# A change to a kernel

A Trainium2 kernel in raw Bass. Each change is traced through the code before it is run; then its result is given, and at the end why.

## The inputs

From the reference program:

~~~python
kernel_name = 'mk_early_fusion_d2_tok_img768_r4_1cc73a'
~~~

The reference program's inputs, by name, type and shape:

~~~text
x: float32 [16, 3, 84, 84]
txt: float32 [16, 128, 192]
L0_tok_W: float32 [192, 3, 16, 16]
L0_tok_b: float32 [192]
L0_tok_alpha_w: float32 []
L0_tok_alpha_a: float32 []
L0_attn_W: float32 [4, 192, 192]
L0_attn_b: float32 [4, 192]
L0_attn_bn_gamma: float32 [4, 192]
L0_attn_bn_beta: float32 [4, 192]
L0_attn_bn_mean: float32 [4, 192]
L0_attn_bn_var: float32 [4, 192]
L0_ffn_phi: float32 [192, 32, 32]
L0_ffn_scale: float32 [1]
L0_ffn_w1: float32 [32, 192, 768]
L0_ffn_b1: float32 [32, 768]
L0_ffn_w2: float32 [32, 768, 192]
L0_ffn_b2: float32 [32, 192]
L1_attn_ln_w: float32 [192]
L1_attn_w_comp: float32 [192, 128]
L1_attn_w_qkv: float32 [128, 576]
L1_attn_w_reso: float32 [128, 48]
L1_attn_qn_w: float32 [16]
L1_attn_kn_w: float32 [16]
L1_attn_w_outgate: float32 [128, 192]
L1_attn_head_decay: float32 [12]
L1_attn_temperature: float32 [1]
L1_attn_w_proj: float32 [192, 192]
L1_attn_memn_w: float32 [192]
L1_attn_ffn_ln_w: float32 [192]
L1_attn_w1: float32 [192, 512]
L1_attn_w2: float32 [192, 512]
L1_attn_w3: float32 [512, 192]
L1_ffn_w_router: float32 [8, 192]
L1_ffn_expert_bias: float32 [8]
L1_ffn_Wg: float32 [8, 384, 192]
L1_ffn_Wu: float32 [8, 384, 192]
L1_ffn_Wd: float32 [8, 192, 384]
L1_ffn_sg: float32 [384, 192]
L1_ffn_su: float32 [384, 192]
L1_ffn_sd: float32 [192, 384]
~~~

## The kernel

This version passes the check below. Parts that the changes do not touch are left out, as marked.

~~~python
import concourse.bass as bass
from concourse import mybir
from contextlib import ExitStack
from dataclasses import dataclass
FP32 = mybir.dt.float32
F32R = mybir.dt.float32r
BF16 = mybir.dt.bfloat16
U32 = mybir.dt.uint32
I32 = mybir.dt.int32
ALU = mybir.AluOpType
ACT = mybir.ActivationFunctionType
AXX = mybir.AxisListType.X
B = 16
D = 192
DC = 96
NPATCH = 25
NTXT = 128
N = NPATCH + NTXT
# ... lines 19 to 26 left out
E1, F1 = 8, 384
ROUND = 1.5 * 2.0 ** 23
TM = 102
# ... lines 30 to 35 left out
HID = 512
HJ1 = HID // 128
TILE_AT = (NPATCH, 0)
# ... lines 39 to 42 left out
    def __init__(self, eng, sem, passed=None):
        self.eng, self.sem, self.base, self.n, self.passed = eng, sem, 0, 0, passed
# ... lines 45 to 51 left out
        self.before = self.n
        self.per_turn = per_turn
        self.base = self.before + i * per_turn
# ... lines 55 to 57 left out
        self.base = 0
        self.n = self.before + turns * self.per_turn
def phase_sems(ctx, nc, phase, names):
    sems = {name: nc.alloc_semaphore(name=f"{phase}_{name}") for name in names.split()}
    def clear():
        nc.clear_and_free_semaphores(list(sems.values()))
        nc.all_engine_barrier()
    ctx.callback(clear)
    return sems
# ... lines 67 to 80 left out
    def sb(name, shape, dt=FP32):
        return ctx.enter_context(nc.sbuf_tensor("pre_" + name, shape, dt))
    return Prepared(ident=sb("ident", [128, 128]), ones=sb("ones", [128, 128]), heads_mask=sb("heads_mask", [DC, DC]),
                    thr_c=sb("thr_c", [DC, 8]), thr_d=sb("thr_d", [DC, 6, DC]),
                    wrow=room[0:DC, 0:8 * D].rearrange("p (k d) -> p k d", k=8), phi=sb("phi", [128, 2, SLOTS]),
                    norm=sb("norm", [128, NG]), phins=sb("phins", [128, 3, SLOTS], F32R))
# ... lines 87 to 90 left out
        def sb(name, shape, dt=FP32):
            return ctx.enter_context(nc.sbuf_tensor("tok_" + name, shape, dt))
        at = 8 * D
        img = room[0:B * 5, at:at + 3 * PATCH * IMGW].rearrange("p (c i w) -> p c i w", c=3, i=PATCH)
        at += 3 * PATCH * IMGW
        sq = room[:, at:at + 2 * SLOTS].rearrange("p (c n) -> p c n", c=2)
# ... lines 97 to 109 left out
        scale = sb("scale", [128, 1])
        ident, ones, phi, norm, wrow, thr_d = pre.ident, pre.ones, pre.phi, pre.norm, pre.wrow, pre.thr_d
# ... lines 112 to 251 left out
        def sb(name, shape, dt=FP32):
            return ctx.enter_context(nc.sbuf_tensor("spk_" + name, shape, dt))
        ident, heads_mask, wrow, thr_c, thr_d = pre.ident, pre.heads_mask, pre.wrow, pre.thr_c, pre.thr_d
# ... lines 255 to 258 left out
        half = sb("half", [128, 2 * TILES])
# ... lines 260 to 495 left out
            def turn(i, u, k, middle, last):
                copy_yT(i)
                if last:
                    copy_xnT(i - 2)
# ... lines 500 to 585 left out
            def turn(i, u, k, middle, last):
                turn_y(i)
                if middle:
                    product_kv(i - 1)
                project_q(i)
                if middle:
                    attend(i - 1)
                project_kv(i, middle)
                if last:
                    turn_xn(i - 2, i + 1)
                if middle:
                    spikes(i - 1, i + 1)
# ... lines 598 to 606 left out
def dispatch(nc, t, psum, slotsT, pre):
# ... lines 608 to 610 left out
    with ExitStack() as ctx:
        def sb(name, shape, dt=FP32):
            return ctx.enter_context(nc.sbuf_tensor("dsp_" + name, shape, dt))
        ident, phins = pre.ident, pre.phins
# ... lines 615 to 622 left out
        top = sb("top", [128, 1])
# ... lines 624 to 779 left out
        def _(pe):
# ... lines 781 to 791 left out
            def slots(T, c):
# ... lines 793 to 800 left out
                for k in range(2):
                    at, dst = k * HALF, psum[0:D_ROWS[c], 4 + 2 * c + k, :]
# ... lines 803 to 824 left out
def soft_experts(nc, t, psum, slotsT):
    HJ = H0 // 128
    ROWS = B * S0
    with ExitStack() as ctx:
        def sb(name, shape, dt=FP32):
            return ctx.enter_context(nc.sbuf_tensor("exp_" + name, shape, dt))
        ident = sb("ident", [128, 128])
        b1rows = sb("b1rows", [DC, 2, 128])
        b1T = sb("b1T", [128, E0 * HJ])
        w1 = sb("w1", [128, 2, 2, H0])
        w1s = sb("w1s", [128, 3, H0], F32R)
        sls = sb("sls", [128, 2, 2, ROWS], F32R)
        w2 = sb("w2", [128, 2, HJ, D])
# ... lines 838 to 884 left out
            def turn(e, u, k, before):
                pool.wait_ge(s["o_ready0"], e + 1)
                pool.wait_ge(s["o_ready1"], e + 1)
                for q in range(4):
                    pool.dma_start(eo_view[q, bass.ds(e * S0, S0), :, :], eo[S0 * q:S0 * q + S0, u, :, :]).then_inc(stored[u], 16)
# ... lines 890 to 903 left out
            def turn(e, u, k, before):
                if not (isinstance(e, int) and e < 2):
                    act.wait_ge(s["o_ps"], 2 * e - 2)
                for j in range(HJ):
                    act.wait_ge(s["h_ps"], HJ * e + j + 1)
                    nc.scalar.activation(hT[:, u, j, :], psum[:, j, :], ACT.Gelu,
                                         bias=b1T[:, bass.ds(e * HJ + j, 1)]).then_inc(s["h_ready"], 1)
                if not (isinstance(e, int) and e == E0 - 1):
                    round_off(e + 1, 1 - u, k + u)
# ... lines 913 to 932 left out
            def turn(e, u, k, before):
                if not (isinstance(e, int) and e == E0 - 1):
                    rest(e + 1, 1 - u)
                if not (isinstance(e, int) and e == 0):
                    outputs(e - 1, 1 - u, before)
# ... lines 938 to 967 left out
            def turn(e, u, k, before):
                hidden(e, u, k)
                if not (isinstance(e, int) and e == 0):
                    output(e - 1, 1 - u, before)
# ... lines 972 to 982 left out
def combine(nc, t, psum, th, wgu, wdT, tc, vgate, decay, kept, stage_T):
    RESO = 4 * HEADS
    with ExitStack() as ctx:
        def sb(name, shape, dt=FP32):
            return ctx.enter_context(nc.sbuf_tensor("cmb_" + name, shape, dt))
        ident = tc.ident
        half = sb("half", [128, 2])
# ... lines 990 to 1001 left out
        xr = sb("xr", [128, 2, D])
# ... lines 1003 to 1013 stand in the diff
        def run(eng, turn):
            turn(0, 0, 0)
            turn(1, 1, 0)
            with eng.Fori(0, B // 2 - 2) as pair:
# ... lines 1018 to 1065 left out
        def _(pool):
# ... lines 1067 to 1074 left out
            for hg in range(HEADS // 4):
                for q in range(4):
                    at = (4 * hg + q) * DH
                    pool.dma_start(tc.memn[32 * q:32 * q + DH, hg:hg + 1], t["attn_memn_w"][at:at + DH].unsqueeze(1),
                                   allow_slow_non_contiguous=True).then_inc(s["proj_in"], 16)
            def fold():
                pool.wait_ge(s["proj_in"], 16 * 16)
                nc.gpsimd.tensor_tensor(tc.wproj[:, :, :], tc.wproj[:, :, :],
                                        tc.memn[:, :].unsqueeze(2).to_broadcast([128, HEADS // 4, D]), ALU.mult)
                pool.wait_ge(s["small_in"], 10 * 16)
# ... lines 1085 to 1099 stand in the diff
            ch = Chain(dve, s["chain"], s["passed"])
            gch = Chain(dve, s["gchain"])
            dve.wait_ge(s["consts_in"], 64)
            nc.vector.tensor_tensor(wcomp[:, :, :], wcomp[:, :, :], lnw[:, :].unsqueeze(2).to_broadcast([DC, 2, 128]),
# ... lines 1104 to 1107 left out
            nc.vector.tensor_scalar(tc.rate[:, :], tc.rate[:, :], 1e-5, 0.999, ALU.max, ALU.min).then_inc(s["rate_ready"], 1)
# ... lines 1109 to 1167 left out
        def _(act):
            def load_gu(e, n):
                rows = (t["ffn_Wg"], t["ffn_Wu"])[n][e, :, :].rearrange("(j p) d -> p j d", p=128)
# ... lines 1171 to 1183 left out
            def copy_d(e):
                act.wait_ge(s["wt_ps"], 3 * e + 1)
                nc.scalar.copy(wdT[:, bass.ds(e, 1), 0:2, :].rearrange("p x j d -> p (x j) d"), psum[:, 6, 0:2 * D].rearrange("p (j d) -> p j d", j=2))
                nc.scalar.copy(wdT[:, bass.ds(e, 1), 2, :].rearrange("p x d -> p (x d)"), psum[:, 7, 0:D]).then_inc(s["wt_out"], 1)
# ... lines 1188 to 1197 stand in the diff
            act.wait_ge(s["gates_in"], 48)
            nc.scalar.activation(tc.rate[:, :], tc.hd[:, :], ACT.Tanh, scale=0.5).then_inc(s["sig"], 1)
            act.wait_ge(s["rate_ready"], 1)
            nc.scalar.activation(tc.ln[:, :], tc.rate[:, :], ACT.Ln).then_inc(s["ln_ready"], 1)
            act.wait_ge(s["df_arg"], 1)
            nc.scalar.activation(decay[:, :, :], decay[:, :, :], ACT.Exp).then_inc(s["df_ready"], 1)
            def turn(b, u, k):
# ... lines 1205 to 1224 left out
                    if more:
                        load_gu(k + 1, 1)
# ... lines 1227 to 1232 stand in the diff
            def product(b, u, k, tile, groups):
                if tile == 0 and groups[0] == 0:
                    pe.wait_ge(s_in[u], LOADS * k + LOADS)
                    if not (isinstance(b, int) and b < 2):
# ... lines 1237 to 1243 left out
            def turned(b):
                pe.wait_ge(s["xr_ready"], b + 1)
                pe.wait_ge(s["xrT_ready"], b)
                for c in range(2):
                    for tile in range(2):
                        rows, at = TILE_ROWS[tile], TILE_AT[tile]
# ... lines 1250 to 1309 left out
class TemporalConstants:
# ... lines 1311 to 1314 left out
    sinw: object
    nw: object
    nwx: object
    wqkv: object
# ... lines 1319 to 1326 stand in the diff
    temp: object
    pos: object
    rate: object
    ln: object
# ... lines 1331 to 1335 left out
def temporal_constants(nc, ctx):
    NHG = HEADS // 4
    def sb(name, shape, dt=FP32):
        return ctx.enter_context(nc.sbuf_tensor("tc_" + name, shape, dt))
    return TemporalConstants(
# ... lines 1341 to 1347 stand in the diff
GATE_LINKS = 13
VALUE_LINKS = 2
def gate_arguments(nc, ch, tc, th, pair, arg_ready, done):
# ... lines 1351 to 1367 left out
def gate_results(nc, ch, tc, vgate, pair, gate_ready, done):
# ... lines 1369 to 1371 left out
    for tile in range(2):
        st = nc.vector.tensor_tensor(vgate[:, bass.ds(pair * 2, 2), tile, :],
                                     p.rearrange("p (b t) h -> p b t h", t=2)[:, :, tile, :],
# ... lines 1375 to 1381 stand in the diff
        def sb(name, shape, dt=FP32):
            return ctx.enter_context(nc.sbuf_tensor("dec_" + name, shape, dt))
        half = sb("half", [128, 2])
        ones = sb("ones", [128, 16])
        lat = sb("lat", [128, 2, N])
# ... lines 1387 to 1393 stand in the diff
        qa = sb("qa", [128, 2, QK])
        qb = sb("qb", [128, 2, QK])
# ... lines 1396 to 1403 stand in the diff
        ogt = sb("ogt", [128, 2, D])
        og = sb("og", [128, 2, 2, D])
        vg = sb("vg", [128, 2, HEADS, DH])
        vgb = sb("vgb", [128, 2, NHG, 4, 32])
        at_ = sb("at", [128, 4, NHG, 128])
# ... lines 1409 to 1413 left out
        part = sb("part", [16, 1])
        ro = sb("ro", [128, 2])
# ... lines 1416 to 1450 stand in the diff
            return isinstance(b, int) and b < 2
        def last(b):
            return isinstance(b, int) and b == B - 1
        @block.sync
        def _(sp):
            def load_lat(b, u):
                sp.dma_start(lat[:, u, :], t["lat_dram"][b, :, :]).then_inc(s_in[u], 16)
            def load_y(b, u):
                for tile in range(2):
                    sp.dma_start(y3[:, u, tile, :], t["y3_dram"][b, TILE_AT[tile]:TILE_AT[tile] + 128, :]).then_inc(y_in[u], 16)
            def load_h(b, u):
# ... lines 1462 to 1475 stand in the diff
                load_h(u, u)
            sp.wait_ge(s["blank_ready"], 3)
            sp.dma_start(sorted_rows(t).rearrange("(t p) w -> p t w", p=128),
                         blank[:, :].unsqueeze(1).to_broadcast([128, RT, ROWW])).then_inc(s["blanked"], 16)
            def step(b, u):
                sp.wait_ge(s["wl_ps"], 2 * b + 2)
# ... lines 1482 to 1511 stand in the diff
            nc.gpsimd.memset(ones[:, :], 1.0)
            nc.gpsimd.memset(part[:, :], 1.0 / 16).then_inc(s["part_ready"], 1)
            nc.gpsimd.memset(half[:, :], -0.5).then_inc(s["half_ready"], 1)
            nc.gpsimd.memset(blank[:, 0:D], 0.0).then_inc(s["blank_ready"], 1)
# ... lines 1516 to 1520 left out
            def front(b):
                pool.wait_ge(s["qk_out"], 2 * b + 2)
                pool.wait_ge(s["qm_ready"], b)
                for tile in range(2):
                    for k in range(2):
                        src = qk[:, tile, :].rearrange("p (a h d) -> p a h d", a=2, d=DH)[:, :, :, 8 - 8 * k:16 - 8 * k]
                        dst = qb[:, tile, :].rearrange("p (a h d) -> p a h d", a=2, d=DH)[:, :, :, 8 * k:8 * k + 8]
# ... lines 1528 to 1542 left out
            def scale_x(f):
                pool.wait_ge(s["ssx_ready"], f + 1)
                pool.wait_ge(s["xr_ready"], f)
                nc.gpsimd.tensor_tensor(rx[:, :], ssx[:, :], half[:, :], ALU.pow).then_inc(s["rx_ready"], 1)
            def add_h(f, u, m):
# ... lines 1548 to 1556 stand in the diff
                gate_values(b, u)
                if not early(b):
                    add_h(b - 2, u, k - 1)
                if not first(b):
                    back(b - 1)
# ... lines 1562 to 1568 left out
        def _(dve):
# ... lines 1570 to 1656 left out
            def post2(b, u, k):
                dve.wait_ge(s["pr_ps"], b + 1)
                dve.wait_ge(s["ro_ready"], b + 1)
                dve.wait_ge(y_in[u], 32 * k + 32)
                if not early(b):
                    dve.wait_ge(s["xr_ready"], b - 1)
                    dve.wait_ge(s["xh_ready"], b - 1)
                dve.wait_ge(s["og_ready"], b + 1)
                for tile in range(2):
                    st = nc.vector.scalar_tensor_tensor(x2[:, u, tile, :], psum[:, 3, tile * D:tile * D + D], ro[:, tile:tile + 1],
                                                        og[:, u, tile, :], ALU.mult, ALU.mult)
                ch.link(st)
                nc.vector.tensor_tensor(x2[:, u, :, :], x2[:, u, :, :], y3[:, u, :, :], ALU.add).then_inc(s["x2_ready"], 1)
            def square_sum(f):
                dve.wait_ge(s["sqx_ready"], f + 1)
# ... lines 1672 to 1691 stand in the diff
                    ch.base, ch.n = LINKS, 0
                else:
# ... lines 1694 to 1701 stand in the diff
                front2(b)
                front2b(b)
# ... lines 1704 to 1712 stand in the diff
                front5(b)
                assert ch.n == LINKS + (not early(b)), ch.n
# ... lines 1715 to 1746 stand in the diff
                    act.wait_ge(s["qb_ready"], b)
# ... lines 1748 to 1751 left out
                    nc.scalar.mul(qk[:, tile, :], psum[:, 2 * tile, 0:QK], 0.5).then_inc(s["qk_out"], 1)
                    nc.scalar.mul(vo[:, tile, :], psum[:, 2 * tile + 1, 0:2 * D], 0.5).then_inc(s["vo_out"], 1)
# ... lines 1754 to 1782 left out
            def square_x(f, u):
                act.wait_ge(s["x2_ready"], f + 1)
                act.wait_ge(s["ssx_ready"], f)
                nc.scalar.activation(xsq[:, :, :], x2[:, u, :, :], ACT.Square).then_inc(s["sqx_ready"], 1)
            def scale_x(f, u):
# ... lines 1788 to 1842 stand in the diff
            pe.wait_ge(s["part_ready"], 1)
# ... lines 1844 to 1850 stand in the diff
                    pe.wait_ge(s["mso_ready"], b - 1)
                for tile in range(2):
                    at = TILE_AT[tile]
# ... lines 1854 to 1860 left out
                    nc.tensor.matmul(psum[:, 2 * tile + 1, D:2 * D], lhs, wog[:, :], start=True, stop=True).then_inc(s["wl_ps"], 1)
            def turn_qk(b, a):
                pe.wait_ge(s["qkf_ready"], b + 1)
                pe.wait_ge(s["qk_out"], 2 * B if last(b) else 2 * b + 3 + a)
                for g in range(NHG):
                    for tile in range(2):
                        rows, at = TILE_ROWS[tile], g * N + TILE_AT[tile]
                        mm = nc.tensor.transpose(psum[:, 2 * a, at:at + rows],
# ... lines 1869 to 1880 stand in the diff
                        lo = 32 * r
                        mm = nc.tensor.matmul(psum[:, 4 + r % 2, 128 * g:128 * g + 128], qkT[lo:lo + DH, 1, g, NPATCH:N],
                                              qkT[lo:lo + DH, 0, g, NPATCH:N], start=True, stop=True)
                mm.then_inc(s["sc_ps"], 1)
# ... lines 1885 to 1933 left out
            def turn_x(f):
                pe.wait_ge(s["xr_ready"], f + 1)
# ... lines 1936 to 2017 stand in the diff
            return ctx.enter_context(nc.sbuf_tensor("l1_" + name, shape, FP32))
        vgate = sb("vgate", [128, B + 1, 2, HEADS])
        decay = sb("decay", [128, 2, HEADS])
        tc = temporal_constants(nc, ctx)
        stage_T = sb("stage_T", [128, 2, 2, F1])
        s = phase_sems(ctx, nc, "l1", "kept0 kept1")
# ... lines 2024 to 2030 stand in the diff
ROWW = 196
# ... lines 2032 to 2037 left out
def routed_mixture(nc, t, psum, h3, wgu, wsT, wdT):
    S = E1
    with ExitStack() as ctx:
        def sb(name, shape, dt=FP32):
            return ctx.enter_context(nc.sbuf_tensor("moe_" + name, shape, dt))
        ident = sb("ident", [128, 128])
        causal = sb("causal", [128, 128])
        ones = sb("ones", [128, 128])
        half = sb("half", [128, NT])
        before = sb("before", [128, E1, E1])
# ... lines 2048 to 2347 left out
            def gate(i):
                u = i % 2
                act.wait_ge(s["gate_ps"], i + 1)
                if i >= 2:
                    act.wait_ge(s["sh_ready"], i - 1)
                nc.scalar.activation(ssg[:, u, :], psum[:, 2 * u, 0:F1], ACT.Silu).then_inc(s["ssg_ready"], 1)
# ... lines 2354 to 2480 left out
            def down(i, e):
                u = i % 2
                pe.wait_ge(s["shT_ready"], i + 1)
                if i >= 2:
                    pe.wait_ge(s["so_ready"], i - 1)
                for j in range(FJ):
                    mm = nc.tensor.matmul(psum[:, 6 + u, 0:D], shT[:, u, j, :], wdT[:, bass.ds(e, 1), j, :].rearrange("p x d -> p (x d)"),
                                          start=(j == 0), stop=(j == FJ - 1))
                mm.then_inc(s["so_ps"], 1)
# ... lines 2490 to 2505 left out
        def sb(name, shape, dt=FP32):
            return ctx.enter_context(nc.sbuf_tensor("ff_" + name, shape, dt))
        h3 = sb("h3", [TM, NT, D])
# ... lines 2509 to 2519 left out
    with nc.psum_tensor("banks", [128, 8, 512], FP32) as psum:
# ... lines 2521 to 2562 left out
~~~

## The check

Each version is built for the chip and then run in the instruction-level simulator with its race detector on. The run must end, and the outputs must be finite and agree with the reference within bounds. A version can fail by a data race, a semaphore race, a deadlock, NaN or inf, wrong values, a read of memory that it has not written, or a refusal by the build. The simulator fills memory that was never written with NaN and refuses most reads of bytes that still belong to an earlier tile.

## Change 1, to the kernel above

~~~diff
--- before.py
+++ after.py
@@ -1003,11 +1003,12 @@
         xrT = sb("xrT", [DC, 2, N])
         lth = sb("lth", [128, N])
         lat = sb("lat", [128, N])
+        graw = sb("graw", [128, 2, 2, HID])
         stage_gu = sb("stage_gu", [128, 2, FJ, D])
         stage_d = sb("stage_d", [DC, 2, F1])
         s = phase_sems(ctx, nc, "cmb", "gu_in0 gu_in1 d_in wt_ps wt_out consts_in wcomp_ready half_ready in0 in1 comb_ps h2_ready var_ready r_ready y_ready y_stored h2_stored xr_ready "
                  "xrT_ps xrT_ready lat_ps lth_ready lat_ready lat_stored reso_ps th_ready chain passed gchain "
-                       "gates_in const_in padded proj_in small_in fold_in sig ln_ready rate_ready df_arg df_ready rdf_ready arg_ready arg_th gate_ready")
+                       "gates_in const_in padded proj_in small_in fold_in folded gw_hi gw_lo sig ln_ready rate_ready df_arg df_ready rdf_ready arg_ready arg_th gate_ready")
         block = ctx.enter_context(nc.Block())
         s_in, gu_in = (s["in0"], s["in1"]), (s["gu_in0"], s["gu_in1"])
         LOADS = 4 * 16
@@ -1085,15 +1086,26 @@
                 for tile in range(2):
                     nc.gpsimd.tensor_tensor(tc.cosw[:, tile, :, :], tc.cosw[:, tile, :, :], tc.nw[:, :, :], ALU.mult)
                     nc.gpsimd.tensor_tensor(tc.sinw[:, tile, :, :], tc.sinw[:, tile, :, :], tc.nwx[:, :, :], ALU.mult)
-                pool.wait_ge(s["fold_in"], 3 * 16)
-                for w in (tc.w1, tc.w2):
-                    nc.gpsimd.tensor_tensor(w[:, :, :], w[:, :, :], tc.nwt[:, :].unsqueeze(2).to_broadcast([DC, 2, HID]), ALU.mult)
+                pool.wait_ge(s["fold_in"], 9 * 16)
+                for c in range(2):
+                    st = nc.gpsimd.tensor_tensor(graw[:, c, :, :].rearrange("p n k -> p (n k)"), graw[:, c, :, :].rearrange("p n k -> p (n k)"),
+                                                 tc.nwt[:, c:c + 1].to_broadcast([128, 2 * HID]), ALU.mult)
+                st.then_inc(s["folded"], 1)
+            def gate_rests():
+                pool.wait_ge(s["gw_hi"], 1)
+                nc.gpsimd.tensor_tensor(tc.gw[:, 1, :, :], graw[:, 0, :, :], tc.gw[:, 0, :, :].bitcast(FP32), ALU.subtract).then_inc(s["gw_lo"], 1)
+                pool.wait_ge(s["gw_lo"], 1)
+                nc.gpsimd.tensor_tensor(tc.gw[64:128, 2, :, :], graw[64:128, 1, :, :], tc.gw[64:128, 2, :, :].bitcast(FP32),
+                                        ALU.subtract).then_inc(s["gw_lo"], 1)
+                pool.wait_ge(s["gw_lo"], 2)
             def turn(b, u, k):
                 pool.wait_ge(s["var_ready"], b + 1)
                 nc.gpsimd.tensor_tensor(r[:, :, :], g[:, 0:2, :], half[:, :].unsqueeze(1).to_broadcast([128, 2, 2]),
                                         ALU.pow).then_inc(s["r_ready"], 1)
                 if isinstance(b, int) and b == 0:
                     fold()
+                if isinstance(b, int) and b == B - 2:
+                    gate_rests()
             run(pool, turn)
         @block.vector
         def _(dve):
@@ -1188,10 +1200,14 @@
             load_d(0)
             for n in range(2):
                 load_gu(0, n)
-            for dst, src in ((tc.w1[:, :, :], t["attn_w1"].rearrange("(c p) k -> p c k", p=DC)),
-                             (tc.w2[:, :, :], t["attn_w2"].rearrange("(c p) k -> p c k", p=DC))):
-                act.dma_start(dst, src).then_inc(s["fold_in"], 16)
-            act.dma_start(tc.nwt[:, :], t["attn_ffn_ln_w"].rearrange("(c p) -> p c", p=DC), allow_slow_non_contiguous=True).then_inc(s["fold_in"], 16)
+            for n, w in enumerate((t["attn_w1"], t["attn_w2"])):
+                act.dma_start(graw[:, 0, n, :], w[0:128, :]).then_inc(s["fold_in"], 16)
+                for half in range(2):
+                    act.dma_start(graw[64 * half:64 * half + 64, 1, n, :], w[128:D, :]).then_inc(s["fold_in"], 16)
+            act.dma_start(tc.nwt[:, 0:1], t["attn_ffn_ln_w"][0:128].unsqueeze(1), allow_slow_non_contiguous=True).then_inc(s["fold_in"], 16)
+            for half in range(2):
+                act.dma_start(tc.nwt[64 * half:64 * half + 64, 1:2], t["attn_ffn_ln_w"][128:D].unsqueeze(1),
+                              allow_slow_non_contiguous=True).then_inc(s["fold_in"], 16)
             for dst, src in ((tc.w3[:, :, :], t["attn_w3"].rearrange("(j p) k -> p j k", p=128)), (tc.causal[:, :], t["causal"]),
                              (tc.causal_b[:, :], t["causal_b"]), (tc.wqkv[:, :], t["attn_w_qkv"]), (tc.wog[:, :], t["attn_w_outgate"])):
                 act.dma_start(dst, src).then_inc(s["const_in"], 16)
@@ -1227,6 +1243,9 @@
                 act.wait_ge(s["reso_ps"], b + 1)
                 nc.scalar.activation(th[:, b, :, :], psum[:, 5, 0:2 * RESO].rearrange("p (t k) -> p t k", t=2),
                                      ACT.Tanh, scale=0.25).then_inc(s["th_ready"], 1)
+                if isinstance(b, int) and b == 1:
+                    act.wait_ge(s["folded"], 1)
+                    nc.scalar.copy(tc.gw[:, 0:3:2, :, :], graw[:, :, :, :]).then_inc(s["gw_hi"], 1)
             run(act, turn)
         @block.tensor
         def _(pe):
@@ -1319,8 +1338,7 @@
     wog: object
     memn: object
     wproj: object
-    w1: object
-    w2: object
+    gw: object
     w3: object
     nwt: object
     hd: object
@@ -1341,7 +1359,7 @@
         ident=sb("ident", [128, 128]), causal=sb("causal", [128, 128]), causal_b=sb("causal_b", [128, N]),
         cosw=sb("cosw", [128, 2, 2, DH]), sinw=sb("sinw", [128, 2, 2, DH]), nw=sb("nw", [128, 2, DH]), nwx=sb("nwx", [128, 2, DH]),
         wqkv=sb("wqkv", [128, 3 * D]), wog=sb("wog", [128, D]), memn=sb("memn", [128, NHG]), wproj=sb("wproj", [128, NHG, D]),
-        w1=sb("w1", [DC, 2, HID]), w2=sb("w2", [DC, 2, HID]), w3=sb("w3", [128, HJ1, D]), nwt=sb("nwt", [DC, 2]),
+        gw=sb("gw", [128, 3, 2, HID], F32R), w3=sb("w3", [128, HJ1, D]), nwt=sb("nwt", [128, 2]),
         hd=sb("hd", [128, HEADS]), temp=sb("temp", [128, 1]), pos=sb("pos", [128, 2]), rate=sb("rate", [128, HEADS]),
         ln=sb("ln", [128, HEADS]), dt=sb("dt", [128, HEADS]), rdf=sb("rdf", [128, 2, HEADS]),
         z=sb("z", [128, 4, HEADS]), w=sb("w", [128, 4, HEADS]), p=sb("p", [128, 4, HEADS]))
@@ -1375,7 +1393,7 @@
                                      tc.rdf[:, tile, :].unsqueeze(1).to_broadcast([128, 2, HEADS]), ALU.mult)
     st.then_inc(gate_ready, 1)
     ch.eng.wait_ge(gate_ready, done)
-def decay_attention(nc, t, psum, th, vgate, decay, h3, tc, kept):
+def decay_attention(nc, t, psum, th, vgate, decay, h3, tc, kept, stage_T):
     NHG = HEADS // 4
     QK = 2 * D
     with ExitStack() as ctx:
@@ -1387,7 +1405,10 @@
         y3 = sb("y3", [128, 2, 2, D])
         qk = sb("qk", [128, 2, QK])
         vo = sb("vo", [128, 2, 2 * D])
-        sq = sb("sq", [128, 2, QK])
+        spent = th[:, :, :, :].rearrange("p b t k -> p (b t k)")
+        sq = spent[:, 0:2 * QK].rearrange("p (t d) -> p t d", t=2)
+        kr = spent[:, 2 * QK:2 * QK + 2 * D].rearrange("p (t d) -> p t d", t=2)
+        qc = spent[:, 2 * QK + 2 * D:2 * QK + 4 * D].rearrange("p (t d) -> p t d", t=2)
         ms = sb("ms", [128, 4 * HEADS])
         rt = sb("rt", [128, 4 * HEADS])
         rq = sb("rq", [128, 4 * HEADS])
@@ -1396,8 +1417,6 @@
         qe = sb("qe", [128, 2, QK])
         qp = sb("qp", [128, 2, D])
         qkf = sb("qkf", [128, 2, 2 * HEADS, 32])
-        kr = sb("kr", [128, 2, D])
-        qc = sb("qc", [128, 2, D])
         den = sb("den", [128, 2, HEADS])
         qkT = sb("qkT", [128, 2, NHG, N])
         kbd = sb("kbd", [128, NHG, 4, 32])
@@ -1416,35 +1435,42 @@
         x2 = sb("x2", [128, 2, 2, D])
         h2 = sb("h2", [128, 2, 2, D])
         xh = sb("xh", [128, 2, 2, D])
-        x3 = sb("x3", [128, 2, 2, D])
         xsq = sb("xsq", [128, 2, D])
         ssx = sb("ssx", [128, 2])
         rx = sb("rx", [128, 2])
-        xr = sb("xr", [128, 2, D])
-        xrT = sb("xrT", [DC, 2, N])
-        gth = sb("gth", [128, HJ1, N])
-        hid = sb("hid", [128, HJ1, N])
+        xr = sb("xr", [128, 2, 256])
+        xrT_even = sb("xrT_even", [128, 2, 2, 2 * N], F32R)
+        xrT_odd = sb("xrT_odd", [128, 2, 2, 2 * N], F32R)
+        gth_odd = sb("gth_odd", [128, 2 * N])
+        stage = stage_T[:, :, :, :].rearrange("p a b f -> p (a b f)")
+        PART = HJ1 * 2 * N
+        hid = stage[:, 0:PART].rearrange("p (j n) -> p j n", j=HJ1)
+        xrT = (xrT_even[:, :, :, :], xrT_odd[:, :, :, :])
+        gth = (stage[:, PART:PART + 2 * N], gth_odd[:, :])
         blank = sb("blank", [128, ROWW])
         ident, causal, causal_b, cosw, sinw = tc.ident, tc.causal, tc.causal_b, tc.cosw, tc.sinw
-        wqkv, wog, wproj, w1, w2, w3 = tc.wqkv, tc.wog, tc.wproj, tc.w1, tc.w2, tc.w3
-        s = phase_sems(ctx, nc, "dec", "gate_ready arg_ready arg_th gchain h_in0 h_in1 sqx_ready ssx_ready rx_ready xr_ready xrT_ps xrT_ready gu_ps gth_ready "
-                       "g2_ready hid_ready dn_ps xh_ready x3_ready x3_stored0 x3_stored1 blank_ready blanked half_ready zeroed in0 in1 y_in0 y_in1 wl_ps qk_out vo_out "
+        wqkv, wog, wproj, gw, w3 = tc.wqkv, tc.wog, tc.wproj, tc.gw, tc.w3
+        s = phase_sems(ctx, nc, "dec", "gate_ready arg_ready arg_th gchain h_in0 h_in1 sqx_ready ssx_ready rx_ready xr_ready xrT_ps xrT_ready xrl_ready gu_ps gth_ready "
+                       "g2_ready hid_ready dn_ps xh_ready x3_ready moved0 moved1 blank_ready blanked half_ready zeroed in0 in1 y_in0 y_in1 wl_ps qk_out vo_out "
                        "sq_ready ms_ready rt_ready qb_ready qm_ready qe_ready kr_ready kc_ps qc_ready qkf_ready turned qkT_ready kbd_ready "
                        "ogt_ready og_ready vg_ready qT_ps qT_ready sc_ps scp_ps masked masked_p ov_ps oT_ready sr_ps ssr_ready ss_ps mso_ready part_ready vgb_ready ro_ready pr_ps x2_ready "
                        "chain")
         block = ctx.enter_context(nc.Block())
         s_in, y_in = (s["in0"], s["in1"]), (s["y_in0"], s["y_in1"])
-        h_in, x3_stored = (s["h_in0"], s["h_in1"]), (s["x3_stored0"], s["x3_stored1"])
+        h_in, moved = (s["h_in0"], s["h_in1"]), (s["moved0"], s["moved1"])
+        PAIRS = B // 2
         def run(eng, turn):
             for b in range(6):
-                turn(b, b % 2, b // 2, (b - 1) // 2)
-            with eng.Fori(0, B // 2 - 4) as pair:
-                turn(pair * 2 + 6, 0, pair + 3, pair + 2)
-                turn(pair * 2 + 7, 1, pair + 3, pair + 3)
+                turn(b, b % 2, b // 2, (b - 1) // 2, b // 2 % 2)
+            with eng.Fori(0, (B - 8) // 4) as quad:
+                for i in range(4):
+                    turn(quad * 4 + 6 + i, i % 2, quad * 2 + 3 + i // 2, quad * 2 + (5 + i) // 2, (3 + i // 2) % 2)
             for b in range(B - 2, B):
-                turn(b, b % 2, b // 2, (b - 1) // 2)
+                turn(b, b % 2, b // 2, (b - 1) // 2, b // 2 % 2)
         def at_least(b, n):
             return not isinstance(b, int) or b >= n
+        def at_most(b, n):
+            return not isinstance(b, int) or b <= n
         def first(b):
             return isinstance(b, int) and b == 0
         def early(b):
@@ -1462,14 +1488,13 @@
                 for tile in range(2):
                     sp.dma_start(h2[:, u, tile, :], t["h2_dram"][b, TILE_AT[tile]:TILE_AT[tile] + 128, :]).then_inc(h_in[u], 16)
             def keep(f, u, m):
-                sp.wait_ge(s["x3_ready"], f + 1)
                 if u == 0:
                     parts = ((1, 0, NPATCH, 0, 0), (0, 0, 77, 0, NPATCH), (0, 77, 128, 1, 0))
                 else:
                     parts = ((1, 0, NPATCH, 1, 51), (0, 0, 26, 1, 76), (0, 26, 128, 2, 0))
                 for tile, r0, r1, k, p0 in parts:
                     sp.dma_start(h3[p0:p0 + r1 - r0, bass.ds(3 * m + k, 1), :].rearrange("p x d -> p (x d)"),
-                                 x3[r0:r1, u, tile, :]).then_inc(x3_stored[u], 16)
+                                 xh[r0:r1, u, tile, :]).then_inc(moved[u], 16)
             for u in range(2):
                 load_lat(u, u)
                 load_y(u, u)
@@ -1482,30 +1507,27 @@
                 load_lat(b + 2, u)
                 sp.wait_ge(s["x2_ready"], b + 1)
                 load_y(b + 2, u)
-            def next_h(g, u):
+            def next_h(g, u, m):
                 sp.wait_ge(s["xh_ready"], g + 1)
-                load_h(g + 2, u)
+                if at_most(g, B - 3):
+                    load_h(g + 2, u)
+                keep(g, u, m)
             step(0, 0)
             step(1, 1)
-            next_h(0, 0)
+            next_h(0, 0, 0)
             step(2, 0)
-            next_h(1, 1)
-            keep(0, 0, 0)
+            next_h(1, 1, 0)
             step(3, 1)
-            next_h(2, 0)
-            keep(1, 1, 0)
-            with sp.Fori(0, B // 2 - 3) as pair:
+            next_h(2, 0, 1)
+            with sp.Fori(0, PAIRS - 3) as pair:
                 step(pair * 2 + 4, 0)
-                next_h(pair * 2 + 3, 1)
-                keep(pair * 2 + 2, 0, pair + 1)
+                next_h(pair * 2 + 3, 1, pair + 1)
                 step(pair * 2 + 5, 1)
-                next_h(pair * 2 + 4, 0)
-                keep(pair * 2 + 3, 1, pair + 1)
-            next_h(B - 3, 1)
-            for f in range(B - 4, B):
-                keep(f, f % 2, f // 2)
+                next_h(pair * 2 + 4, 0, pair + 2)
+            for g in range(B - 3, B):
+                next_h(g, g % 2, g // 2)
             for u in range(2):
-                sp.wait_ge(x3_stored[u], 48 * (B // 2))
+                sp.wait_ge(moved[u], 48 * PAIRS)
             sp.wait_ge(s["blanked"], 16)
         @block.gpsimd
         def _(pool):
@@ -1548,9 +1570,9 @@
                 pool.wait_ge(s["x2_ready"], f + 1)
                 pool.wait_ge(h_in[u], 32 * m + 32)
                 if at_least(f, 2):
-                    pool.wait_ge(s["x3_ready"], f - 1)
+                    pool.wait_ge(moved[u], 48 * m)
                 nc.gpsimd.tensor_tensor(xh[:, u, :, :], x2[:, u, :, :], h2[:, u, :, :], ALU.add).then_inc(s["xh_ready"], 1)
-            def turn(b, u, k, before):
+            def turn(b, u, k, before, v):
                 if not early(b):
                     scale_x(b - 2)
                 front(b)
@@ -1672,20 +1694,27 @@
                 dve.wait_ge(s["rx_ready"], f)
                 ch.link(nc.vector.tensor_reduce(ssx[:, :], xsq[:, :, :], AXX, ALU.add))
                 nc.vector.tensor_scalar(ssx[:, :], ssx[:, :], 1.0 / D, RMS_EPS, ALU.mult, ALU.add).then_inc(s["ssx_ready"], 1)
-            def gated(f, h):
-                dve.wait_ge(s["gth_ready"], 2 * f + h + 1)
-                js = slice(2 * h, 2 * h + 2)
-                nc.vector.scalar_tensor_tensor(gth[:, js, :], gth[:, js, :], 1.0, psum[:, 6:8, 0:N], ALU.add, ALU.mult).then_inc(s["g2_ready"], 1)
-                dve.wait_ge(s["g2_ready"], 2 * f + h + 1)
-                dve.wait_ge(s["dn_ps"], f)
-                nc.vector.scalar_tensor_tensor(hid[:, js, :], gth[:, js, :], 0.5, psum[:, 6:8, N:2 * N], ALU.mult, ALU.mult).then_inc(s["hid_ready"], 1)
-            def add_x(f, u, m):
-                dve.wait_ge(s["dn_ps"], f + 1)
-                dve.wait_ge(s["xh_ready"], f + 1)
-                dve.wait_ge(x3_stored[u], 48 * m)
-                nc.vector.tensor_tensor(x3[:, u, :, :], psum[:, 4, 0:2 * D].rearrange("p (t d) -> p t d", t=2), xh[:, u, :, :],
-                                        ALU.add).then_inc(s["x3_ready"], 1)
-            def turn(b, u, k, before):
+            def gated(m, j, bank):
+                q = m * HJ1 + j
+                dve.wait_ge(s["gth_ready"], q + 1)
+                nc.vector.scalar_tensor_tensor(gth[j % 2], gth[j % 2], 1.0, psum[:, bank, 0:2 * N], ALU.add, ALU.mult).then_inc(s["g2_ready"], 1)
+                dve.wait_ge(s["g2_ready"], q + 1)
+                dve.wait_ge(s["gu_ps"], 2 * q + 2)
+                dve.wait_ge(s["dn_ps"], m)
+                nc.vector.scalar_tensor_tensor(hid[:, j, :], gth[j % 2], 0.5, psum[:, bank + 1, 0:2 * N], ALU.mult, ALU.mult).then_inc(s["hid_ready"], 1)
+            def rest_x(f, u, v):
+                dve.wait_ge(s["xrT_ready"], f + 1)
+                nc.vector.tensor_tensor(xrT[v][:, 1, :, u * N:u * N + N], psum[:, 0, 0:2 * N].rearrange("p (c n) -> p c n", c=2),
+                                        xrT[v][:, 0, :, u * N:u * N + N].bitcast(FP32), ALU.subtract).then_inc(s["xrl_ready"], 1)
+            def add_pair(m, banks):
+                dve.wait_ge(s["dn_ps"], m + 1)
+                for n in range(2):
+                    dve.wait_ge(moved[n], 48 * m + 48)
+                rows = h3[:, bass.ds(3 * m, 2), :]
+                nc.vector.tensor_tensor(rows, psum[0:TM, banks[0], 0:2 * D].rearrange("p (t d) -> p t d", t=2), rows, ALU.add)
+                rows = h3[:, bass.ds(3 * m + 2, 1), :].rearrange("p x d -> p (x d)")
+                nc.vector.tensor_tensor(rows, psum[0:TM, banks[1], 0:D], rows, ALU.add).then_inc(s["x3_ready"], 1)
+            def turn(b, u, k, before, v):
                 if first(b):
                     ch.base, ch.n = 0, 0
                 elif early(b):
@@ -1694,8 +1723,8 @@
                     ch.base, ch.n = 2 * LINKS + 1 + (b - 2) * (LINKS + 2), 0
                     square_sum(b - 2)
                 front1(b, u)
-                if at_least(b, 3):
-                    gated(b - 3, 0)
+                if at_least(b, 4):
+                    gated(k - 2, 2 * u, 6)
                 front1b(b, u)
                 if not first(b):
                     mask(b - 1, 0)
@@ -1704,9 +1733,11 @@
                 if not first(b):
                     mask_patches(b - 1)
                     mask(b - 1, 1)
-                if at_least(b, 3):
-                    gated(b - 3, 1)
+                if at_least(b, 4):
+                    gated(k - 2, 2 * u + 1, 6)
                 front3(b, u)
+                if not early(b):
+                    rest_x(b - 2, u, 1 - v)
                 front4(b)
                 if not first(b):
                     post1(b - 1)
@@ -1715,32 +1746,35 @@
                 if not first(b):
                     post1b(b - 1)
                     post2(b - 1, 1 - u, before)
-                if at_least(b, 3):
-                    add_x(b - 3, 1 - u, k - 1 if u else k - 2)
+                if at_least(b, 4) and u:
+                    add_pair(k - 2, (4, 6))
             run(dve, turn)
             ch.base, ch.n = 2 * LINKS + 1 + (B - 2) * (LINKS + 2), 0
             square_sum(B - 2)
-            gated(B - 3, 0)
+            gated(PAIRS - 2, 0, 6)
             mask(B - 1, 0)
             mask_patches(B - 1)
             mask(B - 1, 1)
-            gated(B - 3, 1)
+            gated(PAIRS - 2, 1, 6)
+            rest_x(B - 2, 0, (PAIRS - 1) % 2)
             post1(B - 1)
+            gated(PAIRS - 2, 2, 6)
             post1b(B - 1)
-            post2(B - 1, 1, B // 2 - 1)
-            add_x(B - 3, 1, B // 2 - 2)
-            for h in range(2):
-                gated(B - 2, h)
+            post2(B - 1, 1, PAIRS - 1)
             square_sum(B - 1)
-            add_x(B - 2, 0, B // 2 - 1)
-            for h in range(2):
-                gated(B - 1, h)
-            add_x(B - 1, 1, B // 2 - 1)
+            gated(PAIRS - 2, 3, 6)
+            add_pair(PAIRS - 2, (4, 5))
+            rest_x(B - 1, 1, (PAIRS - 1) % 2)
+            for j in range(HJ1):
+                gated(PAIRS - 1, j, 2 if j % 2 else 6)
+            add_pair(PAIRS - 1, (4, 5))
         @block.scalar
         def _(act):
             act.wait_ge(s["arg_ready"], 1)
             nc.scalar.activation(tc.p[:, :, :], tc.p[:, :, :], ACT.Tanh, scale=0.5).then_inc(s["arg_th"], 1)
             act.wait_ge(s["zeroed"], 3)
+            for n in range(2):
+                act.wait_ge(kept[n], 48 * E1)
             def evacuate(b):
                 for tile in range(2):
                     act.wait_ge(s["wl_ps"], 2 * b + tile + 1)
@@ -1788,55 +1822,56 @@
                 act.wait_ge(s["rx_ready"], f + 1)
                 act.wait_ge(s["xrT_ps"], f)
                 for tile in range(2):
-                    st = nc.scalar.activation(xr[:, tile, :], x2[:, u, tile, :], ACT.Copy, scale=rx[:, tile:tile + 1])
+                    nc.scalar.activation(xr[:, tile, 0:D], x2[:, u, tile, :], ACT.Copy, scale=rx[:, tile:tile + 1])
+                    st = nc.scalar.activation(xr[:, tile, D:256], x2[:, u, tile, 128:D], ACT.Copy, scale=rx[:, tile:tile + 1])
                 st.then_inc(s["xr_ready"], 1)
-            def copy_xrT(f):
+            def copy_xrT(f, u, m, v):
                 act.wait_ge(s["xrT_ps"], f + 1)
-                act.wait_ge(s["gu_ps"], 2 * f)
-                nc.scalar.copy(xrT[:, :, :], psum[0:DC, 0, 0:2 * N].rearrange("p (c n) -> p c n", c=2)).then_inc(s["xrT_ready"], 1)
-            def gate(f, h):
-                act.wait_ge(s["gu_ps"], 2 * f + h + 1)
-                if not first(f):
-                    act.wait_ge(s["hid_ready"], 2 * f + h - 1)
-                nc.scalar.activation(gth[:, 2 * h:2 * h + 2, :], psum[:, 6:8, 0:N], ACT.Tanh, scale=0.5).then_inc(s["gth_ready"], 1)
-            def turn(b, u, k, before):
+                if at_least(m, 2):
+                    act.wait_ge(s["gu_ps"], 2 * HJ1 * (m - 1))
+                nc.scalar.copy(xrT[v][:, 0, :, u * N:u * N + N], psum[:, 0, 0:2 * N].rearrange("p (c n) -> p c n", c=2)).then_inc(s["xrT_ready"], 1)
+            def gate(m, j, bank):
+                q = m * HJ1 + j
+                act.wait_ge(s["gu_ps"], 2 * q + 1)
+                if at_least(m, 1) or j > 1:
+                    act.wait_ge(s["hid_ready"], q - 1)
+                nc.scalar.activation(gth[j % 2], psum[:, bank, 0:2 * N], ACT.Tanh, scale=0.5).then_inc(s["gth_ready"], 1)
+            def turn(b, u, k, before, v):
                 if not early(b):
                     square_x(b - 2, u)
                 evacuate(b)
                 if not first(b):
                     turned_q(b - 1)
-                if at_least(b, 3):
-                    gate(b - 3, 0)
+                if at_least(b, 4):
+                    gate(k - 2, 2 * u, 6)
                 if not first(b):
                     turned_k(b - 1)
                 if not early(b):
                     scale_x(b - 2, u)
                 root(b)
                 tanh_exp(b)
+                if at_least(b, 4):
+                    gate(k - 2, 2 * u + 1, 6)
                 if not early(b):
-                    copy_xrT(b - 2)
-                if at_least(b, 3):
-                    gate(b - 3, 1)
+                    copy_xrT(b - 2, u, k - 1, 1 - v)
                 if not first(b):
                     output(b - 1)
             run(act, turn)
             square_x(B - 2, 0)
             turned_q(B - 1)
-            gate(B - 3, 0)
+            gate(PAIRS - 2, 0, 6)
             turned_k(B - 1)
             scale_x(B - 2, 0)
-            copy_xrT(B - 2)
-            gate(B - 3, 1)
+            gate(PAIRS - 2, 1, 6)
+            copy_xrT(B - 2, 0, PAIRS - 1, (PAIRS - 1) % 2)
             output(B - 1)
-            gate(B - 2, 0)
-            gate(B - 2, 1)
+            gate(PAIRS - 2, 2, 6)
             square_x(B - 1, 1)
+            gate(PAIRS - 2, 3, 6)
             scale_x(B - 1, 1)
-            copy_xrT(B - 1)
-            gate(B - 1, 0)
-            gate(B - 1, 1)
-            for n in range(2):
-                act.wait_ge(kept[n], 48 * E1)
+            copy_xrT(B - 1, 1, PAIRS - 1, (PAIRS - 1) % 2)
+            for j in range(HJ1):
+                gate(PAIRS - 1, j, 2 if j % 2 else 6)
         @block.tensor
         def _(pe):
             pe.wait_ge(s["half_ready"], 1)
@@ -1844,7 +1879,7 @@
             def project(b, u, k):
                 pe.wait_ge(s_in[u], 16 * k + 16)
                 if not (isinstance(b, int) and b < 3):
-                    pe.wait_ge(s["xrT_ready"], b - 2)
+                    pe.wait_ge(s["xrl_ready"], b - 2)
                 if not first(b):
                     pe.wait_ge(s["qk_out"], 2 * b)
                     pe.wait_ge(s["vo_out"], 2 * b)
@@ -1869,12 +1904,12 @@
                                                  qkf[0:rows, tile, 12 * a + 4 * g:12 * a + 4 * g + 4, :].rearrange("p h d -> p (h d)"),
                                                  ident[0:rows, 0:rows])
                 mm.then_inc(s["turned"] if a else s["qT_ps"], 1)
-            def scores(b, half_):
+            def scores(b, half_, added=None):
                 if half_ == 0:
                     pe.wait_ge(s["qT_ready"], b + 1)
                     pe.wait_ge(s["qkT_ready"], b + 1)
-                    if at_least(b, 3):
-                        pe.wait_ge(s["x3_ready"], b - 2)
+                    if added is not None:
+                        pe.wait_ge(s["x3_ready"], added)
                 pe.wait_ge(s["masked"], 2 * b + half_)
                 for g in range(NHG):
                     for r in (2 * half_, 2 * half_ + 1):
@@ -1936,82 +1971,87 @@
                 for c in range(2):
                     for tile in range(2):
                         rows, at = TILE_ROWS[tile], c * N + TILE_AT[tile]
-                        mm = nc.tensor.transpose(psum[0:DC, 0, at:at + rows], xr[0:rows, tile, c * DC:c * DC + DC], ident[0:rows, 0:rows])
+                        mm = nc.tensor.transpose(psum[:, 0, at:at + rows], xr[0:rows, tile, 128 * c:128 * c + 128], ident[0:rows, 0:rows])
                 mm.then_inc(s["xrT_ps"], 1)
-            def gate_up(f, j):
-                pe.wait_ge(s["xrT_ready"], f + 1)
-                if j % 2 == 0 and (j or not first(f)):
-                    pe.wait_ge(s["hid_ready"], 2 * f + j // 2)
-                for n, w in enumerate((w1, w2)):
-                    for c in range(2):
-                        mm = nc.tensor.matmul(psum[:, 6 + j % 2, n * N:n * N + N], w[:, c, 128 * j:128 * j + 128], xrT[:, c, :],
-                                              start=(c == 0), stop=(c == 1))
-                if j % 2:
-                    mm.then_inc(s["gu_ps"], 1)
-            def down(f, masked):
-                pe.wait_ge(s["hid_ready"], 2 * f + 2)
+            PARTS = ((2, 1, 1), (1, 0, 0), (0, 1, 0), (2, 0, 1), (0, 0, 0))
+            def gate_up(m, j, n, v, bank):
+                q = m * HJ1 + j
+                if n == 0:
+                    pe.wait_ge(s["xrl_ready"], 2 * m + 2)
+                    if j or at_least(m, 1):
+                        pe.wait_ge(s["hid_ready"], q - 1 if isinstance(m, int) and m == PAIRS - 1 and j else q)
+                    if j == 0 and at_least(m, 1):
+                        pe.wait_ge(s["x3_ready"], PAIRS - 2 if isinstance(m, int) and m == PAIRS - 1 else m)
+                for i, (wp, xp, c) in enumerate(PARTS):
+                    mm = nc.tensor.matmul(psum[:, bank + n, 0:2 * N], gw[:, wp, n, 128 * j:128 * j + 128], xrT[v][:, xp, c, :],
+                                          start=(i == 0), stop=(i == len(PARTS) - 1))
+                mm.then_inc(s["gu_ps"], 1)
+            def down(m, masked, banks):
+                pe.wait_ge(s["hid_ready"], HJ1 * m + HJ1)
                 pe.wait_ge(s["masked"], masked)
-                if not first(f):
-                    pe.wait_ge(s["x3_ready"], f)
-                for tile in range(2):
-                    at = TILE_AT[tile]
+                if at_least(m, 1):
+                    pe.wait_ge(s["x3_ready"], m)
+                for tile in range(3):
                     for j in range(HJ1):
-                        mm = nc.tensor.matmul(psum[:, 4, tile * D:tile * D + D], hid[:, j, at:at + 128], w3[:, j, :],
-                                              start=(j == 0), stop=(j == HJ1 - 1))
+                        mm = nc.tensor.matmul(psum[0:TM, banks[tile // 2], (tile % 2) * D:(tile % 2) * D + D], hid[:, j, TM * tile:TM * tile + TM],
+                                              w3[:, j, :], start=(j == 0), stop=(j == HJ1 - 1))
                 mm.then_inc(s["dn_ps"], 1)
-            def turn(b, u, k, before):
+            def turn(b, u, k, before, v):
                 project(b, u, k)
-                gating = at_least(b, 3)
+                gating = at_least(b, 4)
                 if gating:
-                    gate_up(b - 3, 0)
+                    gate_up(k - 2, 2 * u, 0, v, 6)
                 if not first(b):
                     turn_qk(b - 1, 0)
                 if gating:
-                    gate_up(b - 3, 1)
+                    gate_up(k - 2, 2 * u, 1, v, 6)
                 if not first(b):
                     turn_qk(b - 1, 1)
-                    scores(b - 1, 0)
+                    scores(b - 1, 0, k - 2 if gating and not u and at_least(k, 3) else None)
                 if gating:
-                    gate_up(b - 3, 2)
+                    gate_up(k - 2, 2 * u + 1, 0, v, 6)
                 if not first(b):
                     scores_patches(b - 1)
                 if gating:
-                    gate_up(b - 3, 3)
+                    gate_up(k - 2, 2 * u + 1, 1, v, 6)
                 if not first(b):
                     scores(b - 1, 1)
                     if not early(b):
                         turn_x(b - 2)
                     values(b - 1, 1 - u)
-                if gating:
-                    down(b - 3, 2 * b)
+                if gating and u:
+                    down(k - 2, 2 * b, (4, 6))
                 sums(b)
                 if not first(b):
                     sums_out(b - 1)
                     proj(b - 1)
                     sums_turned(b - 1)
             run(pe, turn)
-            gate_up(B - 3, 0)
+            last_v = (PAIRS - 1) % 2
+            gate_up(PAIRS - 2, 0, 0, 1 - last_v, 6)
             turn_qk(B - 1, 0)
-            gate_up(B - 3, 1)
+            gate_up(PAIRS - 2, 0, 1, 1 - last_v, 6)
             turn_qk(B - 1, 1)
-            scores(B - 1, 0)
-            gate_up(B - 3, 2)
+            scores(B - 1, 0, PAIRS - 2)
+            gate_up(PAIRS - 2, 1, 0, 1 - last_v, 6)
             scores_patches(B - 1)
-            gate_up(B - 3, 3)
+            gate_up(PAIRS - 2, 1, 1, 1 - last_v, 6)
             scores(B - 1, 1)
             turn_x(B - 2)
             values(B - 1, 1)
-            down(B - 3, 2 * B)
+            gate_up(PAIRS - 2, 2, 0, 1 - last_v, 6)
+            gate_up(PAIRS - 2, 2, 1, 1 - last_v, 6)
             sums_out(B - 1)
             proj(B - 1)
             sums_turned(B - 1)
-            for j in range(HJ1):
-                gate_up(B - 2, j)
-            down(B - 2, 2 * B)
+            gate_up(PAIRS - 2, 3, 0, 1 - last_v, 6)
+            gate_up(PAIRS - 2, 3, 1, 1 - last_v, 6)
+            down(PAIRS - 2, 2 * B, (4, 5))
             turn_x(B - 1)
             for j in range(HJ1):
-                gate_up(B - 1, j)
-            down(B - 1, 2 * B)
+                for n in range(2):
+                    gate_up(PAIRS - 1, j, n, last_v, 2 if j % 2 else 6)
+            down(PAIRS - 1, 2 * B, (4, 5))
 def temporal_attention(nc, t, psum, h3, wgu, wdT):
     with ExitStack() as ctx:
         def sb(name, shape):
@@ -2024,7 +2064,7 @@
         kept = (s["kept0"], s["kept1"])
         with nc.sbuf_tensor("l1_th", [128, B, 2, 4 * HEADS], FP32) as th:
             combine(nc, t, psum, th, wgu, wdT, tc, vgate, decay, kept, stage_T)
-            decay_attention(nc, t, psum, th, vgate, decay, h3, tc, kept)
+            decay_attention(nc, t, psum, th, vgate, decay, h3, tc, kept, stage_T)
 PAIRS = 2 * B * N
 RT = (PAIRS + E1 * 127) // 128
 ROWS = RT * 128
~~~

### Trace

1. Hunks in order, constants first: B=16, N=153, D=192, HID=512, HJ1=4, and HEADS=12 from the `12 * a` slices.
 - combine: adds `graw` [128,2,2,512] and the semaphores folded, gw_hi, gw_lo. Pool folds `graw`, ACT copies it to `tc.gw`, and Pool subtracts at b=14.
 - combine loads: `fold_in` goes from three DMAs to nine, and `nwt` becomes [128,2].
 - constants: w1 and w2 become `gw` [128,3,2,512] F32R.
 - decay buffers: sq, kr, qc move into `th`; hid and gth[0] move into `stage_T`; x3 is dropped; xr is 256 wide; xrT becomes two F32R buffers.
 - decay loops: `run` steps by four turns and passes v. SP moves xh into h3 and counts `moved`.
 - decay compute: DVE, ACT and PE work on pairs of batches in banks 6/7, 4/6, 4/5 and 2/3.

2. Loads. Per weight there is one load of rows 0:128 and two of rows 128:192, so six; `nwt` adds 1+2. That is nine, and `pool.wait_ge(s["fold_in"], 9 * 16)` matches. Partitions 0:64 and 64:128 of `graw[:, 1]` hold the same 64 rows, and nwt column 1 is doubled the same way. Every byte of `graw` and `nwt` is written before the fold.

3. Could the split of `gw` race? Pool increments folded after both multiplies; each Pool core runs its own share in order, and completion needs all cores. ACT at b=1 waits for it, then writes parts 0 and 2. Pool at b=14 waits for gw_hi, writes part 1, waits for gw_lo 1, then rewrites partitions 64:128 of part 2 in place. The combine `run` is Fori(0,6) after turns 0 and 1; its tail is left out, but 14 and 15 remain for it. ACT's wait needs only Pool's turn 0, whose fold needs DMA counts, so no cycle shows. In ACT's function `half` becomes a loop name; the printed ACT lines never use the tile of that name.

4. Is the product complete? Part 2 over K=128 is [hi; lo] of rows 128:192. xr columns 128:192 and `xr[:, tile, D:256]` both hold x2 columns 128:192, so chunk 1 is [x; x]. PARTS gives (2,1,1)=(hi+lo)·xlo, (1,0,0)=lo·xhi, (0,1,0)=hi·xlo, (2,0,1)=(hi+lo)·xhi, (0,0,0)=hi·xhi. Only lo·lo of chunk 0 is missing, which is tiny. Output is 306 fp32 columns, 1224 of 2048 bytes in a bank.

5. Aliases. `th` has 16·2·48 = 1536 elements; sq 768 + kr 384 + qc 384 = 1536, an exact fit. The gate arguments read `th` before `arg_ready`, as far as the printed lines tell; ACT waits for arg_ready before evacuate, and qk_out follows that. `stage_T` has 1536 elements; hid 1224 + gth 306 = 1530. Its old readers are the kept DMAs. ACT now waits for `kept[n]` before its turns, and DVE writes hid only after gth_ready. Both are ordered.

6. Space. Decay: xr +512, xrT +8568, gth and hid −3672, x3 −3072, sq/kr/qc −6144, gw +4096, net +288 bytes per partition. Combine grows by about 12 KiB and its total cannot be formed from the printed lines.

7. `run`: turns 0–5, then two trips of four, 6–13, then 14 and 15. At b=6: k=3, before=2, v=1. At b=9 (quad 0, i=3): k=4, before=4, v=0. All equal b//2, (b−1)//2 and b//2%2. ACT and DVE write buffer 1−v for pair k−1, and PE reads v for pair k−2; the parities agree.

8. xrT reuse. Pair 2 overwrites pair 0's buffer at turn 6. `act.wait_ge(s["gu_ps"], 2 * HJ1 * (m - 1))` is 8, all eight groups of pair 0, issued in turns 4 and 5. DVE's low half follows xrT_ready. PE reads after xrl_ready 2m+2, so all 306 columns are present.

9. Bank 0 now has a second reader, `rest_x`. project(3) waits for xrl_ready 1, project(b) for b−2, which covers the turn_x of the turn before. In the tail, turn_x(15) needs xr_ready 16, which needs square_sum(15), behind rest_x(14) on DVE. The banks of values and sums are left out.

10. Banks 6/7. gate_up of group q waits for hid_ready q, so group q−1 is fully read. gate waits for gu_ps 2q+1, gated for 2q+2 before bank 7. gth[j%2] is reused after hid_ready q−1, the group two back. down(m) puts its third tile in bank 6 after hid_ready 4m+4, and the next gate_up waits for x3_ready m. Bank 4: scores at b=6 waits for x3_ready 1, at the tail for 6; add_pair(5) supplies it.

11. Last pair: m=7, j=0 waits for hid 28, x3 6; bank 6 was last used for output by pair 5, since down(6) takes 4/5. j=1 in banks 2/3 waits for 28; j=2 in bank 6 waits for 29 (j=0 read); j=3 waits for 30 (j=1 read). Bank 3's proj was read by post2(15), behind xrl_ready 16. Bank 5 before down(6) is covered by masked 32 for scores; other users are unseen.

12. h3 rows. u=0 fills tile 3m rows 0:25 and 25:102, then 3m+1 rows 0:51. u=1 fills 51:76, 76:102, then 3m+2 rows 0:102. This matches columns 0:306 of hid. Three DMAs of 16 give 48 per keep. add_pair(0) waits for moved 48 on both; keep(1) sits after step(2), needing x2_ready 3, produced long before turn 5. add_h(2) waits for moved[0] 48 before rewriting xh. SP's loop ends with next_h(12), then 13, 14, 15; the last two skip load_h.

13. Tail cycles? PE issues gate_up(6,2) on hid 26, which gated(6,1) supplied. ACT: output(15), gate 2, square_x(15), gate 3, scale_x(15). DVE: post1, gated 2, post1b, post2, square_sum(15), gated 3, add_pair(6), rest_x(15). square_sum needs sqx after gate 2, and gate 3 needs gate_up 3 on hid 27. No loop, unless output(15) waits for something of post1b; its lines are left out.

14. Operands: each DVE op has one PSUM input, Pool touches SBUF only, and both halves of the in-place subtraction start at partition 64. The fp32 view of F32R bytes is read only after the writer's semaphore.

15. Weighing: counts, parities, aliases and bank handovers all close on printed lines. The riskiest new access is down's third tile in bank 6, closed by `pe.wait_ge(s["hid_ready"], HJ1 * m + HJ1)` and the next gate_up's x3_ready wait. What remains is unseen: DVE's later read of bank 0, output(15) against post1b, and combine's space. The forecast is a pass.

Verdict before the run: it passes the check (chance of passing: 77 in 100).

### Result

The version passed the check. It also gave the right result on a Trainium2 chip.

## Why change 1 passed

A near version was refused by the build:

~~~text
AssertionError: ran out of SBUF while allocating tensor dec_xrT (dt.float32r[128, 2, 2, 2, 306]); need 9792B, have 6112B (base=223232, top=229344)
  line 2545, in mix_over_time: temporal_attention(nc, t, psum, h3, wgu, wdT)
  line 2060, in temporal_attention: decay_attention(nc, t, psum, th, vgate, decay, h3, tc, kept)
  line 1440, in decay_attention: xrT = sb("xrT", [128, 2, 2, 2, 2 * N], F32R)
  line 1400, in sb: return ctx.enter_context(nc.sbuf_tensor("dec_" + name, shape, dt))
~~~

From that version to this one (the hunks that bear on the fault; 6 others are left out):

~~~diff
--- before.py
+++ after.py
@@ -1393,5 +1394,5 @@
     st.then_inc(gate_ready, 1)
     ch.eng.wait_ge(gate_ready, done)
-def decay_attention(nc, t, psum, th, vgate, decay, h3, tc, kept):
+def decay_attention(nc, t, psum, th, vgate, decay, h3, tc, kept, stage_T):
     NHG = HEADS // 4
     QK = 2 * D
@@ -1405,5 +1406,8 @@
         qk = sb("qk", [128, 2, QK])
         vo = sb("vo", [128, 2, 2 * D])
-        sq = sb("sq", [128, 2, QK])
+        spent = th[:, :, :, :].rearrange("p b t k -> p (b t k)")
+        sq = spent[:, 0:2 * QK].rearrange("p (t d) -> p t d", t=2)
+        kr = spent[:, 2 * QK:2 * QK + 2 * D].rearrange("p (t d) -> p t d", t=2)
+        qc = spent[:, 2 * QK + 2 * D:2 * QK + 4 * D].rearrange("p (t d) -> p t d", t=2)
         ms = sb("ms", [128, 4 * HEADS])
         rt = sb("rt", [128, 4 * HEADS])
@@ -1414,6 +1418,4 @@
         qp = sb("qp", [128, 2, D])
         qkf = sb("qkf", [128, 2, 2 * HEADS, 32])
-        kr = sb("kr", [128, 2, D])
-        qc = sb("qc", [128, 2, D])
         den = sb("den", [128, 2, HEADS])
         qkT = sb("qkT", [128, 2, NHG, N])
@@ -1438,7 +1440,12 @@
         rx = sb("rx", [128, 2])
         xr = sb("xr", [128, 2, 256])
-        xrT = sb("xrT", [128, 2, 2, 2, 2 * N], F32R)
-        gth = sb("gth", [128, 2, 2 * N])
-        hid = sb("hid", [128, HJ1, 2 * N])
+        xrT_even = sb("xrT_even", [128, 2, 2, 2 * N], F32R)
+        xrT_odd = sb("xrT_odd", [128, 2, 2, 2 * N], F32R)
+        gth_odd = sb("gth_odd", [128, 2 * N])
+        stage = stage_T[:, :, :, :].rearrange("p a b f -> p (a b f)")
+        PART = HJ1 * 2 * N
+        hid = stage[:, 0:PART].rearrange("p (j n) -> p j n", j=HJ1)
+        xrT = (xrT_even[:, :, :, :], xrT_odd[:, :, :, :])
+        gth = (stage[:, PART:PART + 2 * N], gth_odd[:, :])
         blank = sb("blank", [128, ROWW])
         ident, causal, causal_b, cosw, sinw = tc.ident, tc.causal, tc.causal_b, tc.cosw, tc.sinw
@@ -1767,4 +1774,6 @@
             nc.scalar.activation(tc.p[:, :, :], tc.p[:, :, :], ACT.Tanh, scale=0.5).then_inc(s["arg_th"], 1)
             act.wait_ge(s["zeroed"], 3)
+            for n in range(2):
+                act.wait_ge(kept[n], 48 * E1)
             def evacuate(b):
                 for tile in range(2):
@@ -1864,6 +1873,4 @@
             for j in range(HJ1):
                 gate(PAIRS - 1, j, 2 if j % 2 else 6)
-            for n in range(2):
-                act.wait_ge(kept[n], 48 * E1)
         @block.tensor
         def _(pe):
@@ -2058,5 +2065,5 @@
         with nc.sbuf_tensor("l1_th", [128, B, 2, 4 * HEADS], FP32) as th:
             combine(nc, t, psum, th, wgu, wdT, tc, vgate, decay, kept, stage_T)
-            decay_attention(nc, t, psum, th, vgate, decay, h3, tc, kept)
+            decay_attention(nc, t, psum, th, vgate, decay, h3, tc, kept, stage_T)
 PAIRS = 2 * B * N
 RT = (PAIRS + E1 * 127) // 128
~~~

The place closest to breaking is SBUF space. The builder's rule, shown by the message, is that each tile must fit what is left of a partition. At `dec_xrT` the near version needs 9792 B and has 6112 B, 3680 short; its `gth` (2448 B) and `hid` (4896 B) were still to come.

This version makes `sq`, `kr` and `qc` views of `th` through `spent`, freeing 3072+1536+1536 = 6144 B before that point. So 12256 B are left. The two xrT buffers take the same 9792 B, leaving 2464. `hid` and the even `gth` become views of `stage_T`, so only `gth_odd` (1224) and `blank` (784) follow, leaving about 456 B before any padding. Both aliases are needed: with the `th` views alone, 2464 B would hold `gth` but not `hid`.

The views fit: 768+384+384 = 1536 elements of `th`, and 1224+306 = 1530 of 1536 in `stage_T`. Sharing `stage_T` also brings in the DMAs counted by `kept`. `act.wait_ge(kept[n], 48 * E1)` now stands before ACT's turns, and DVE writes `hid` only after `gth_ready`, so those transfers finish first. In the near version that wait stood last, where no tile shared those bytes. The build stopped first, so an early overwrite is not run.

The trace in hindsight. The forecast was right. Step 5 decided it, with exact view sizes and the moved `kept` wait; steps 8 to 12 closed the handovers. Step 6's net of +288 B recounts correctly but never reached a total; the message now supplies one, about 456 B spare. Step 10 is false in "the next gate_up waits for x3_ready m": after down(m) the next pair's gate_up waits for m+1, except the last pair, which waits for 6. Steps 9, 11, 13 and 15 left doubts on hidden lines about banks 0 and 5, `output(15)` and combine's space; the build and the check settle these for this version.

To carry over. When tiles grow in a nearly full SBUF phase and others become views of older buffers, add up the bytes at each allocation, check each view's extent, and find the wait that ends the old buffer's last transfer before the first new write.
